# A change to a kernel

A Trainium2 kernel in raw Bass. Each change is traced through the code before it is run; then its result is given, and at the end why.

## The inputs

The reference program's inputs, by name, type and shape:

~~~text
L0_attn_x: float32 [4, 512, 128]
L0_attn_Wq: float32 [128, 128]
L0_attn_bq: float32 [128]
L0_attn_Wk: float32 [128, 128]
L0_attn_bk: float32 [128]
L0_attn_Wv: float32 [128, 128]
L0_attn_bv: float32 [128]
L0_attn_Wo: float32 [128, 128]
L0_attn_bo: float32 [128]
L0_attn_rel_key: float32 [256, 8]
L0_ffn_w_gate: int32 [384, 128]
L0_ffn_w_up: int32 [384, 128]
L0_ffn_w_down: int32 [128, 384]
L1_attn_qW: float32 [4, 32, 32]
L1_attn_qb: float32 [4, 32]
L1_attn_kW: float32 [4, 32, 32]
L1_attn_kb: float32 [4, 32]
L1_attn_vW: float32 [4, 32, 32]
L1_attn_vb: float32 [4, 32]
L1_attn_oW: float32 [4, 32, 32]
L1_attn_ob: float32 [4, 32]
L1_attn_J: float32 [128]
L1_ffn_gate_w: float32 [8, 128]
L1_ffn_w1: float32 [512, 8, 128]
L1_ffn_b1: float32 [8, 512]
L1_ffn_w2: float32 [128, 8, 512]
L1_ffn_b2: float32 [8, 128]
~~~

## The kernel

This version passes the check below. Parts that the changes do not touch are left out, as marked.

~~~python
import numpy as np
import concourse.bass as bass
from concourse import mybir
from contextlib import ExitStack
class Signal:
    def __init__(self, sem, per):
        self.sem, self.per = sem, per
    def at(self, batch, n):
        return batch * self.per + n
def build_sandwich(nc, X, Wq, bq, Wk, bk, Wv, bv, Wo, bo, rel_key, w_gate, w_up, w_down,
                   qW, qb, kW, kb, vW, vb, oW, ob, J, gate_w, w1, b1, w2, b2, out):
    f32, f32r, i32, u32 = mybir.dt.float32, mybir.dt.float32r, mybir.dt.int32, mybir.dt.uint32
# ... lines 13 to 15 left out
    B, S, E = X.shape
    P = 128
    T = S // P
    NREL, D = rel_key.shape
    H = E // D
# ... lines 21 to 24 left out
    NST = S // QS
    SPT = P // QS
    BPT = P // QB
    RR = QB * D
    HID = w_gate.shape[0]
    FT = HID // P
    NF, NE, _ = w1.shape
    MF = NF // P
    GH = 4
    HG = H // GH
    GR = GH * D
    KC = S // P
    NCH = HG * KC * GH
    QD = E // 4
    SCALE = float(D) ** -0.5
    DEQ = 1.0 / 127.0
    LN_EPS, QN_EPS = 1e-5, 1e-6
    MASKED = -1e30
# ... lines 43 to 49 stand in the diff
    assert HO * D == RR == 64 and HO == QB and E == P
    AM, QV, QS_BANK, B7 = 4, 5, 6, 7
    FILLS = {"H": (2, 4, 6, 8), "R": tuple(range(0, 4 * T, 2)),
# ... lines 53 to 58 stand in the diff
        other = [[] for _ in range((B + 2) * SL)]
        def put(r, first, stage, b, n, every=1):
            if 0 <= b < B:
                for k in range(n):
                    other[r * SL + first + k * every].append((stage, b))
        for r in range(B + 2):
            a, f, q = r, r - 1, r - 2
            late = 2 if q >= 1 else 0
            put(r, 0, "Q", q - 1, 5)
            if a < B:
                put(r, 0, "R", a, 4)
            put(r, 0, "A", a - 1, 6)
            put(r, 6, "N", q - 1, 2)
            if a < B:
                put(r, 6 + late, "F", f, 7)
                put(r, 13 + late, "R", a, 4)
                put(r, 17 + late, "F", f, 17)
                put(r, 34 + late, "R", a, 4)
                put(r, 34 + late, "F", f, 1)
                put(r, 38 + late, "F", f, 12)
            else:
                put(r, 6 + late, "F", f, 37)
            if a == 0:
                put(r, 1, "W", 0, 46)
# ... lines 83 to 88 stand in the diff
            if q - 1 == 1:
                put(r, 45, "N", 1, 15)
# ... lines 91 to 97 stand in the diff
        for r in range(B + 2):
            a, q = r, r - 2
            if a < B:
                yield ("A", a)
            for s in range(SL):
                now = [("A", a)] if a < B else []
                quat = [("Q", q)] if 0 <= q < B else []
# ... lines 105 to 122 stand in the diff
        piece = met.get((stage, b), 0)
        met[stage, b] = piece + 1
        if piece in FILLS.get(stage, ()):
            fill_no[stage, b, piece] = len(fill_no)
        if piece in TURNS.get(stage, ()):
            turn_no[stage, b, piece] = len(turn_no)
            if stage == "N" and b < LAST:
# ... lines 130 to 133 left out
    def take(stages, quat_first=False):
        begun = {}
        for stage, b in plan(quat_first):
            if stage in stages:
                if (stage, b) not in begun:
                    begun[stage, b] = stages[stage](b)
                next(begun[stage, b], None)
    ctx = ExitStack()
    with ctx:
        nc.disable_value_cache = True
        def sb(name, shape, dt=f32):
            return ctx.enter_context(nc.sbuf_tensor(name, shape, dt))
        def sem(name):
            return ctx.enter_context(nc.semaphore(name))
        ident = sb("ident", [P, P])
# ... lines 149 to 176 left out
        w1T = sb("w1T", [P, NE, NF])
# ... lines 178 to 180 left out
        b2_sb = sb("b2_sb", [NE, P])
# ... lines 182 to 191 left out
        xnT = sb("xnT", [P, S])
# ... lines 193 to 208 left out
        k_half = sb("k_half", [P, 2, S], f32r)
        q_half = sb("q_half", [P, 2, S], f32r)
        v2_two = sb("v2_two", [P, 2, T, H, D + 1])
        late = sb("late", [P, (SLOTS + 3) * S])
        head_probs = late[:, 0:SLOTS * S].rearrange("p (a s) -> p a s", a=SLOTS)
        outT2 = late[:, SLOTS * S:(SLOTS + 1) * S]
        attn2 = late[:, (SLOTS + 1) * S:(SLOTS + 2) * S].rearrange("p (t e) -> p t e", t=T)
        attnT2 = late[:, (SLOTS + 2) * S:(SLOTS + 3) * S]
        den2 = sb("den2", [P, T, GH])
        moe_h = late[:, 0:2 * MF * S].rearrange("p (a f s) -> p a f s", a=2, f=MF)
        acc = attn2
        gates_T = outT2[0:NE, :].rearrange("p (t s) -> p t s", t=T)
# ... lines 221 to 227 left out
        assert o0 + 3 * P == (SLOTS + 3) * S
        qbias_in = hid[0:1, 0, :].rearrange("a (m w o) -> a m w o", m=4, w=4)
        qbias_row = hid[0:1, 1, :].rearrange("a (m w o) -> a m w o", m=4, w=4)
# ... lines 231 to 237 stand in the diff
        gate_in = sb("gate_in", [NE, P])
        rel_rows = sb("rel_rows", [P, NREL])
        space = probsT[:].rearrange("p t o r i -> p (t o r i)")
# ... lines 241 to 244 left out
        W1, W2, W3 = NF, NF + MF * P, NF + MF * P + MF
        wc = part(4 * (W3 + P)).rearrange("p (a n) -> p a n", a=4)
# ... lines 247 to 250 left out
        yx = part(2 * P).rearrange("p (a n) -> p a n", a=2)
# ... lines 252 to 257 left out
        x_dram = [nc.dram_tensor(f"x_by_expert_{b}", [ROWS, P], f32, kind="Internal").ap() for b in range(LAST)]
        y_dram = [nc.dram_tensor(f"y_by_expert_{b}", [ROWS, P], f32, kind="Internal").ap() for b in range(LAST)]
# ... lines 260 to 262 left out
        top8 = sb("top8", [P, T, 8])
        top_idx = sb("top_idx", [P, T, 8], u32)
        top_idx_f = sb("top_idx_f", [P, T, 8])
        gates = sb("gates", [P, T, NE])
        gates2 = sb("gates2", [P, T, NE])
        top_p = sb("top_p", [P, LAST, T, 2])
# ... lines 269 to 271 left out
        before, all_ones = head_T[:, 0:P], head_T[:, P:2 * P]
# ... lines 273 to 280 left out
        ps = ctx.enter_context(nc.psum_tensor("ps", [P, 8, 512], f32))
# ... lines 282 to 302 left out
        heads_zero = sem("heads_zero")
        b7_full = sem("b7_full")
        b7_free = sem("b7_free")
# ... lines 306 to 322 left out
        attnT_ready = Signal(sem("attnT_ready"), T)
        ge_ready = Signal(sem("ge_ready"), FT)
        qnorm_ready = Signal(sem("qnorm_ready"), 2)
# ... lines 326 to 332 stand in the diff
        outT2_ready = Signal(sem("outT2_ready"), HG)
        turned2_ps = Signal(sem("turned2_ps"), HG)
        attn2_ready = Signal(sem("attn2_ready"), HG)
# ... lines 336 to 338 left out
        gatesT_ps = Signal(sem("gatesT_ps"), 1)
        gatesT_ready = Signal(sem("gatesT_ready"), 1)
        accb_ps = Signal(sem("accb_ps"), 1)
        acc_ready = Signal(sem("acc_ready"), 1)
# ... lines 343 to 360 left out
        hb_ready = Signal(sem("hb_ready"), NT)
        hv_ready = Signal(sem("hv_ready"), NT)
        tanh_ready = Signal(sem("tanh_ready"), NT)
        hx_ready = Signal(sem("hx_ready"), NT)
# ... lines 365 to 367 left out
        y_gathered = [sem(f"y_gathered{b}") for b in range(LAST)]
# ... lines 369 to 374 left out
        def _(sp):
# ... lines 376 to 378 left out
            sp.dma_start(x_all[:, 0, :, :], X[0].rearrange("(t p) e -> p t e", p=P)).then_inc(ld_x, 16)
# ... lines 380 to 387 left out
            for hh in range(2):
                for i in range(QB):
                    sp.dma_start(q_bias_rep[hh * RR + i * D:hh * RR + (i + 1) * D, :],
                                 bq.rearrange("(z c d) -> z d c", z=2, d=D)[hh],
                                 allow_slow_non_contiguous=True).then_inc(ld_bias, 16)
            for b in range(1, B):
                sp.dma_start(x_all[:, b, :, :], X[b].rearrange("(t p) e -> p t e", p=P)).then_inc(ld_x, 16)
# ... lines 395 to 401 left out
            sp.dma_start(b2_sb[:], b2).then_inc(ld_moe, 16)
            sp.dma_start(w1_in, w1.rearrange("(m p) e d -> p m e d", p=P)).then_inc(ld_moe, 16)
            sp.dma_start(w2_in[:], w2).then_inc(ld_moe, 16)
            for m, w in enumerate(MATS):
                for c in range(4):
                    rows = slice(c * QD, (c + 1) * QD)
                    for p0, n, by in ([(0, 4, 1)], [(0, 2, 2), (1, 2, 2)], [(0, 2, 1), (2, 2, 1)],
                                      [(i, 1, 1) for i in range(4)])[c]:
                        w0 = c ^ p0
# ... lines 411 to 450 stand in the diff
                    sp.wait_ge(av_ps.sem, av_ps.at(B, 0))
                    sp.dma_start(b2_rep, b2.rearrange("(a e) d -> a e d", a=1).broadcast_to([P, NE, P])
                                 ).then_inc(ld_b2, 16)
# ... lines 454 to 460 left out
                for j in range(NX):
# ... lines 462 to 464 left out
                    if n >= 0:
                        sp.wait_ge(yx_ready.sem, yx_ready.at(b, n + 1))
                        sp.dma_start(y_dram[b][n * P:(n + 1) * P, :], yx[:, (b * NT + n) % 2, :]
# ... lines 468 to 473 left out
            def sums(b):
# ... lines 475 to 477 left out
                yield
            def all_experts(b):
                for _ in range(NE):
# ... lines 481 to 487 stand in the diff
            done = [0]
            def step(ins):
                done[0] += 1
                ins.then_inc(pool_step, 1)
                pool.wait_ge(pool_step, done[0])
            step(pool.memset(ident[:], 0.0))
            step(pool.affine_select(out=ident[:], in_=ident[:], compare_op=ALU.not_equal, fill=1.0,
# ... lines 495 to 497 left out
            for r in (0, RR):
                m = eighth_mask[r:r + RR, :]
                step(pool.affine_select(out=m, in_=m, compare_op=ALU.is_ge, fill=0.0,
                                        base=0, pattern=[[-D, QB]], channel_multiplier=1))
                step(pool.affine_select(out=m, in_=m, compare_op=ALU.is_ge, fill=0.0,
                                        base=D - 1, pattern=[[D, QB]], channel_multiplier=-1))
# ... lines 504 to 528 left out
            def relative(b):
                for t in range(T):
                    pool.wait_ge(b7_free, fill_no["H", b, 4] + 1)
                    if b * T + t >= 2:
                        pool.wait_ge(scores_ready.sem, scores_ready.at(b, SPT * (t - 1)))
                    pool.tensor_tensor(
# ... lines 535 to 538 left out
                        op=ALU.mult).then_inc(qwide_ready.sem, 1)
                    for _ in range(4):
                        yield
            def attention(b):
# ... lines 543 to 545 left out
                pool.memset(probs[:, :, P:S], 0.0).then_inc(probs_zero.sem, 1)
                yield
            def weights(b):
                for _ in range(45):
                    yield
# ... lines 551 to 557 stand in the diff
                if b == 0:
                    pool.wait_ge(b7_free, fill_no["R", LAST, 4 * T - 2] + 1)
                    pool.memset(all_ones, 1.0)
                    step(pool.memset(before, 1.0))
# ... lines 562 to 567 left out
                for _ in range(RANKED - 2):
                    yield
                if b == LAST:
                    return
                for _ in range(2):
# ... lines 573 to 580 left out
            def by_expert(b):
# ... lines 582 to 599 left out
            def sums(b):
# ... lines 601 to 612 left out
        def copy_pT(eng, copy, o, done, b, n):
# ... lines 614 to 617 left out
            copy(probsT[:, 0:c, o, :, (n % SPT) * QB:(n % SPT + 1) * QB],
                 ps[:, 2 * (n % 2) + o, 0:c * P].rearrange("p (c r i) -> p c r i", r=2 * HO, i=QB)
                 ).then_inc(done.sem, 1)
        def prep_copy(eng, copy, n, done):
# ... lines 622 to 635 left out
            last.then_inc(done, 1)
        @block.scalar
        def _(act):
            def copy(o, i):
                return nc.scalar.activation(o, i, ACT.Copy)
# ... lines 641 to 650 left out
            for r in range(0, P, RR):
                for i in range(QB):
                    c = S - QB - NREL + 1 + i
                    rows = slice(r + i * D, r + (i + 1) * D)
                    act.dma_start(toep[rows, c:c + NREL], rel_rows[rows, :]).then_inc(toep_dma, 16)
# ... lines 656 to 658 left out
            def full(stage, b, piece):
                act.wait_ge(b7_full, fill_no[stage, b, piece] + 1)
            bank7 = ps[:, B7, :]
            def head(b):
# ... lines 663 to 665 left out
                copy(head_T[:], bank7).then_inc(b7_free, 1)
# ... lines 667 to 671 left out
                nc.scalar.activation(qT[:], bank7, ACT.Identity, bias=q_bias[:]).then_inc(b7_free, 1)
# ... lines 673 to 676 left out
                nc.scalar.activation(kT_far_two[:, b % 2, :], bank7, ACT.Identity, bias=far_bias[:]
                                     ).then_inc(b7_free, 1)
# ... lines 679 to 683 left out
                copy(v_two[:, b % 2, :, :, 0:D], bank7.rearrange("p (t h d) -> p t h d", t=T, d=D)
                     ).then_inc(b7_free, 1)
# ... lines 686 to 728 left out
            def ffn(b):
# ... lines 730 to 732 left out
                copy(xnT[:], bank7).then_inc(b7_free, 1)
# ... lines 734 to 747 left out
                copy(xnT[:], bank7).then_inc(b7_free, 1)
                yield
                nc.scalar.preload_act_table_set("natural_log_exp_and_others")
                for w in range(2):
# ... lines 752 to 756 left out
                    nc.scalar.activation(lin_sq, bank7, ACT.Square, bias=qbias_col[:, 1 - w:2 - w]
                                         ).then_inc(b7_free, 1)
# ... lines 759 to 761 left out
                    nc.scalar.activation(lin_sq, bank7, ACT.Ln, bias=eps_col[:]).then_inc(b7_free, 1)
                    act.wait_ge(b7_free, fill_no["F", b, 29 + 4 * w] + 1)
# ... lines 764 to 767 left out
                copy(v2_two[:, b % 2, :, :, 0:D], bank7.rearrange("p (t h d) -> p t h d", t=T, d=D)
                     ).then_inc(b7_free, 1)
                yield
            def quat(b):
                banks = quat_banks(b)
                for i in range(NCH):
                    act.wait_ge(s2_ready.sem, s2_ready.at(b, i + 1))
                    if b * NCH + i >= SLOTS:
                        act.wait_ge(av2_ps.sem, av2_ps.at(b, i // GH - 1))
                    nc.scalar.activation(head_probs[:, i % SLOTS, :], ps[:, banks[i % len(banks)], :], ACT.Exp,
                                         bias=j_bias[:]).then_inc(e2_ready.sem, 1)
                    yield
            def norm(b):
                yield
                full("N", b, 0)
                copy(attnT2, bank7).then_inc(b7_free, 1)
                for _ in range(7):
                    yield
                full("N", b, 7)
                copy(xnT[:], bank7).then_inc(b7_free, 1)
                yield
                yield
# ... lines 790 to 800 stand in the diff
                    n = j - 1
                    if 0 <= n < NT:
                        act.wait_ge(up_ps.sem, up_ps.at(b, n + 1))
                        if b * NT + n >= 3:
# ... lines 805 to 827 stand in the diff
                  "D": all_experts})
        @block.vector
        def _(dve):
            chain = [0]
# ... lines 832 to 835 left out
            def full(stage, b, piece):
                dve.wait_ge(b7_full, fill_no[stage, b, piece] + 1)
            bank7 = ps[:, B7, :]
            def copy(o, i):
                return nc.vector.tensor_copy(o, i)
            nc.vector.memset(ps[:, AM, :], 0.0).then_inc(rep_ready, 1)
            dve.wait_ge(ld_attn, 9 * 16)
            copy(rel_first, rel_in[:, 0:1, :].broadcast_to([P, H, D])).then_inc(rep_ready, 1)
            copy(rel_rep, rel_in[:].unsqueeze(2).broadcast_to([P, NREL // P, QS, D])).then_inc(rep_ready, 1)
            for z in range(2):
                copy(wq_rep[:, :, z, :, :],
                     w_qkvo[:, 0, z * RR:(z + 1) * RR].rearrange("p (c d) -> p c d", d=D)
                     .unsqueeze(2).broadcast_to([P, HO, QB, D])).then_inc(rep_ready, 1)
            dve.wait_ge(rel_copied, 1)
            copy(toep[:, 0:NREL], rel_rows[:, 0:1].broadcast_to([P, NREL])).then_inc(toep_base, 1)
            copy(toep[:, NREL:S], rel_rows[:, NREL - 1:NREL].broadcast_to([P, S - NREL])).then_inc(toep_base, 1)
# ... lines 852 to 891 left out
            def spread_xn(x, no):
                if no in scattered_by:
                    dve.wait_ge(scattered.sem, scattered.at(scattered_by[no], 0))
                for t in range(T):
                    nc.vector.tensor_scalar(xn[:, t, :], x[:, t, :], moments[:, t, 0:1], rstd[:, t:t + 1],
                                            ALU.subtract, ALU.mult).then_inc(xn_ready, 1)
            def add_normed(x, y, no, free):
# ... lines 899 to 908 left out
                if free:
                    carried.then_inc(b7_free, 1)
# ... lines 911 to 918 left out
            def token_tiles(bank):
                return ps[:, bank, :].rearrange("p (t e) -> p t e", t=T)
            def head(b):
                dve.wait_ge(ld_x, 16 * (1 if b == 0 else B))
# ... lines 923 to 927 left out
            def relative(b):
                if b == 0:
                    dve.wait_ge(ld_bias, 2 * QB * 16)
                for t in range(T):
                    for half in range(2):
# ... lines 933 to 944 left out
                        last.then_inc(b7_free, 1)
                        yield
            SIGN = {0: "+---", 1: "+++-", 2: "+-++", 3: "++-+"}
            def weights(b):
                dve.wait_ge(ld_ffn, 3 * 16)
                nc.vector.tensor_scalar(wf_in, wi_in[:], DEQ, None, ALU.mult).then_inc(wf_ready, 1)
                for k in range(NPREP):
# ... lines 952 to 959 left out
                    elif k < 16:
# ... lines 961 to 964 left out
                        nc.vector.tensor_tensor(out=w_quat[:, m, :, :], in0=w_quat[:, m, :, :],
                                                in1=signs[:].unsqueeze(2).broadcast_to([P, 4, QD]),
                                                op=ALU.mult).then_inc(signs_done, 1)
# ... lines 968 to 996 left out
            def divide_tile(b, t):
                dve.wait_ge(turned_ps.sem, turned_ps.at(b, t + 1))
                divide(AM, attn[:].rearrange("p (k g d) -> p k g d", g=GH, d=D),
                       den[:].rearrange("p (k g) -> p k g", g=GH)).then_inc(attn_ready.sem, 1)
# ... lines 1001 to 1026 left out
            def ffn(b):
# ... lines 1028 to 1033 left out
                for f in range(FT):
                    yield
                    dve.wait_ge(ge_ready.sem, ge_ready.at(b, f + 1))
                    nc.vector.scalar_tensor_tensor(out=hid[:, f, :], in0=hid[:, f, :], scalar=1.0,
                                                   in1=bank7, op0=ALU.add, op1=ALU.mult).then_inc(b7_free, 1)
# ... lines 1039 to 1041 left out
                    nc.vector.scalar_tensor_tensor(out=hid[:, f, :], in0=hid[:, f, :], scalar=0.5,
                                                   in1=bank7, op0=ALU.mult, op1=ALU.mult).then_inc(b7_free, 1)
# ... lines 1044 to 1051 left out
                for w, (half, done) in enumerate(((k_half, k_half_ready), (q_half, q_half_ready))):
                    dve.wait_ge(qnorm_ready.sem, qnorm_ready.at(b, w + 1))
                    if b >= 1:
                        for hg in range(HG):
                            spread = (k_spread, q_spread)[w][hg]
                            dve.wait_ge(spread.sem, spread.at(b, 0))
# ... lines 1058 to 1060 left out
                    nc.vector.tensor_tensor(out=half[:, 1, :], in0=lin, in1=half[:, 0, :].bitcast(f32),
                                            op=ALU.subtract).then_inc(done.sem, 1)
                    for _ in range(4):
                        yield
            def quat(b):
                for hg in range(HG):
                    for _ in range(18 if hg == 0 else 14):
                        yield
                    dve.wait_ge(av2_ps.sem, av2_ps.at(b, KC * (hg + 1)))
                    copy(outT2, ps[:, QV, :]).then_inc(outT2_ready.sem, 1)
                    yield
                    yield
                    if hg == 0 and b >= 1:
                        full("N", b - 1, 0)
                    dve.wait_ge(turned2_ps.sem, turned2_ps.at(b, hg + 1))
                    divide(QV, attn2.rearrange("p t (k g d) -> p t k g d", g=GH, d=D)[:, :, hg, :, :],
                           den2[:]).then_inc(attn2_ready.sem, 1)
            def norm(b):
# ... lines 1079 to 1082 left out
                yield from add_normed(x, token_tiles(B7), turn_no["N", b, 7], True)
# ... lines 1084 to 1097 left out
                step(nc.vector.tensor_tensor(out=router[:], in0=router_e[:], in1=per_token(router_s[:, :, 0:1]),
                                             op=ALU.mult))
                carry_wait().then_inc(b7_free, 1)
                for t in range(T):
                    last = nc.vector.max(top8[:, t, :], router[:, t, :])
                step(last)
                carry_wait()
                for t in range(T):
                    last = nc.vector.max_index(top_idx[:, t, :], top8[:, t, :], router[:, t, :])
# ... lines 1107 to 1110 left out
                for j, g in enumerate((gates, gates2)):
# ... lines 1112 to 1114 left out
                if b == LAST:
                    for j, g in enumerate((gates, gates2)):
                        last = nc.vector.tensor_tensor(out=g[:], in0=g[:], in1=per_token(top8[:, :, j:j + 1]),
                                                       op=ALU.mult)
                    step(last)
                    nc.vector.tensor_tensor(out=gates[:], in0=gates[:], in1=gates2[:], op=ALU.add
# ... lines 1121 to 1127 stand in the diff
                yield
                full("N", b, 14)
                found = bank7[:, 0:T * NE].rearrange("p (t e) -> p t e", t=T)
                totals = bank7[:, T * NE:(T + 1) * NE]
                work = router[:].rearrange("p t e -> p (t e)").rearrange("p (e n) -> p e n", e=NE)
                step(nc.vector.tensor_tensor(out=work, in0=totals.unsqueeze(2).broadcast_to([P, NE, S // P]),
                                             in1=steps[:].unsqueeze(1).broadcast_to([P, NE, S // P]), op=ALU.is_gt))
                step(nc.vector.tensor_reduce(n_of, work, axis=AXX, op=ALU.add))
                step(nc.vector.tensor_tensor(out=sums_in, in0=n_of.unsqueeze(1).broadcast_to([P, NE, NE]),
                                             in1=up_to, op=ALU.mult))
                step(nc.vector.tensor_reduce(tiles_to, sums_in, axis=AXX, op=ALU.add))
                step(nc.vector.tensor_tensor(out=n_of, in0=tiles_to, in1=n_of, op=ALU.subtract))
                step(nc.vector.scalar_tensor_tensor(out=rank, in0=n_of.unsqueeze(1).broadcast_to([P, T, NE]),
                                                    scalar=float(P), in1=found, op0=ALU.mult, op1=ALU.add))
                nc.vector.tensor_tensor(out=gates[:], in0=gates[:], in1=rank, op=ALU.mult)
                step(nc.vector.tensor_tensor(out=gates2[:], in0=gates2[:], in1=rank, op=ALU.mult))
                nc.vector.tensor_reduce(row_f[:, :, 0], gates[:], axis=AXX, op=ALU.add).then_inc(b7_free, 1)
# ... lines 1145 to 1150 left out
                nc.vector.tensor_scalar(tile_at[:, b, :], e_of, float(NE - 1), None, ALU.min
                                        ).then_inc(tiles_ready.sem, 1)
                yield
# ... lines 1154 to 1160 stand in the diff
                                                       ).then_inc(hx_ready.sem, 1)
                    if j < NT:
                        dve.wait_ge(xT_ps.sem, xT_ps.at(b, j + 1))
                        copy(xgT[:, (b * NT + j) % 2, :], ps[:, 3, 0:P]).then_inc(xgT_ready.sem, 1)
                    n = j - 3
                    if 0 <= n < NT:
# ... lines 1167 to 1177 stand in the diff
                        nc.vector.scalar_tensor_tensor(out=hv[:, (b * NT + n) % 2, :], in0=hv[:, (b * NT + n) % 2, :],
                                                       scalar=1.0 / GELU_C, in1=hb[:, n % 3, :],
                                                       op0=ALU.add, op1=ALU.mult).then_inc(hv_ready.sem, 1)
                    yield
            def finish(x, y, part_y):
# ... lines 1183 to 1185 left out
                for t in range(T):
                    last = nc.vector.tensor_scalar(part_y[:, t, :], y[:, t, :], moments[:, t, 0:1],
                                                   rstd[:, t:t + 1], ALU.subtract, ALU.mult)
                step(last)
                nc.vector.tensor_tensor(out=x, in0=x, in1=part_y, op=ALU.add).then_inc(x_final.sem, 1)
            def sums(b):
                yield
                dve.wait_ge(y_gathered[b], 16 * 2 * T)
                for t in range(T):
                    last = nc.vector.tensor_scalar(acc_x[:, t, :], y_got[b % 2][:, t, 0, :], top_p[:, b, t, 0:1], None,
                                                   ALU.mult)
                step(last)
                for t in range(T):
                    last = nc.vector.scalar_tensor_tensor(out=acc_x[:, t, :], in0=y_got[b % 2][:, t, 1, :],
                                                          scalar=top_p[:, b, t, 1:2], in1=acc_x[:, t, :],
                                                          op0=ALU.mult, op1=ALU.add)
                step(last)
                yield from finish(x_all[:, b, :, :], acc_x, y_x)
# ... lines 1204 to 1216 stand in the diff
                    yield
                for _ in finish(x_all[:, b, :, :], acc, y_out):
                    pass
                yield
            take({"H": head, "R": relative, "W": weights, "A": attention, "F": ffn, "Q": quat, "N": norm,
                  "X": by_expert, "C": sums, "D": all_experts})
        @block.tensor
        def _(pe):
            mm = nc.tensor.matmul
# ... lines 1226 to 1228 left out
            def fill(stage, b, piece):
                if fill_no[stage, b, piece]:
                    pe.wait_ge(b7_free, fill_no[stage, b, piece])
            def turn(bank, no):
                for t in range(T):
                    pe.wait_ge(xn_ready, T * no + t + 1)
                    last = nc.tensor.transpose(ps[:, bank, t * P:(t + 1) * P], xn[:, t, :], ident[:])
                return last
            def project(bank, w, which, src):
                mm(ps[:, bank, :], bias_pick[:], bias_hl[:, which, :].unsqueeze(1).broadcast_to([P, T, P]),
                   start=True, stop=False, skip_group_check=True)
                for t in range(T):
                    last = mm(ps[:, bank, t * P:(t + 1) * P], src[:, t * P:(t + 1) * P], w,
# ... lines 1242 to 1247 left out
            mm(ps[:, 0, NREL:NREL + 1], rel_first, ident[:, 0:1], start=True, stop=True).then_inc(rel_ps, 1)
            def head(b):
# ... lines 1250 to 1256 left out
                mm(bank7, w_qkvo[:, 0, :], head_T[:], start=True, stop=True).then_inc(b7_full, 1)
# ... lines 1258 to 1260 left out
                mm(bank7, w_qkvo[:, 1, :], head_T[:], start=True, stop=True).then_inc(b7_full, 1)
# ... lines 1262 to 1281 left out
            def weights(b):
# ... lines 1283 to 1313 left out
                mm(ps[:, QV, 0:1], ones[:], j_sum[:], start=True, stop=True).then_inc(bias_ps, 1)
# ... lines 1315 to 1322 left out
                mm(ps[:, 6, P:2 * P], ones[:], row[:, 3, :], start=False, stop=True).then_inc(bias_ps, 1)
# ... lines 1324 to 1326 left out
            def scores(b, n):
                t = n // SPT
                if n % SPT == 0:
                    pe.wait_ge(qwide_ready.sem, qwide_ready.at(b, t + 1))
                    pe.wait_ge(b7_free, fill_no["R", b, 4 * t + 2] + 1)
# ... lines 1332 to 1379 left out
            def attention(b):
# ... lines 1381 to 1383 left out
                def attn_T(t):
                    pe.wait_ge(attn_ready.sem, attn_ready.at(b, t + 1))
                    nc.tensor.transpose(ps[:, AM, 0:P], attn[:], ident[:]).then_inc(attnT_ps.sem, 1)
# ... lines 1387 to 1389 left out
                pe.wait_ge(b7_free, fill_no["H", b, 8] + 1)
# ... lines 1391 to 1416 left out
            def ffn(b):
# ... lines 1418 to 1430 left out
                for f in range(FT):
                    for piece, w in ((7, wgT), (9, wuT)):
                        fill("F", b, piece + 4 * f)
                        mm(bank7, w[:, f * P:(f + 1) * P], xnT[:], start=True, stop=True).then_inc(b7_full, 1)
# ... lines 1435 to 1450 left out
                for piece, w in ((27, 1), (31, 0)):
                    fill("F", b, piece)
                    mm(bank7, wq2[:, w, :], xnT[:], start=True, stop=True).then_inc(b7_full, 1)
# ... lines 1454 to 1456 left out
                    mm(bank7, same_part[:], lin_sq, start=True, stop=True).then_inc(b7_full, 1)
# ... lines 1458 to 1460 left out
                for t in range(T):
                    last = mm(bank7[:, t * P:(t + 1) * P], xnT[:, t * P:(t + 1) * P], wq2[:, 2, :],
# ... lines 1463 to 1465 left out
            def quat(b):
                banks = quat_banks(b)
                R = len(banks)
                pe.wait_ge(b7_free, fill_no["F", b, 35] + 1)
                if b >= 1:
                    pe.wait_ge(e2_ready.sem, e2_ready.at(b, 0))
                if R > 1:
                    pe.wait_ge(pT_dve.sem, pT_dve.at(B, 0))
                    pe.wait_ge(pT_act.sem, pT_act.at(B, 0))
                for i in range(NCH + 5):
                    hg, kc, g = i // (KC * GH), i // GH % KC, i % GH
                    if i < NCH:
                        if i % (KC * GH) == 0:
                            pe.wait_ge(k_spread[hg].sem, k_spread[hg].at(b + 1, 0))
# ... lines 1480 to 1486 stand in the diff
                    if i >= 19 and (i - 19) % (KC * GH) == 0:
                        pe.wait_ge(outT2_ready.sem, outT2_ready.at(b, (i - 19) // (KC * GH) + 1))
                        turn_out(QV, outT2).then_inc(turned2_ps.sem, 1)
                    yield
            def values(b, j):
                hg, kc = j // KC, j % KC
                pe.wait_ge(e2_ready.sem, e2_ready.at(b, GH * (j + 1)))
                if kc == 0 and b + hg:
                    pe.wait_ge(attn2_ready.sem, attn2_ready.at(b, hg))
                for g in range(GH):
                    last = mm(ps[32 * g:32 * g + D + 1, QV, :], v2_two[:, b % 2, kc, hg * GH + g, :],
                              head_probs[:, (GH * j + g) % SLOTS, :], start=(kc == 0), stop=(kc == KC - 1))
                last.then_inc(av2_ps.sem, 1)
            def norm(b):
                fill("N", b, 0)
                pe.wait_ge(attn2_ready.sem, attn2_ready.at(b, HG))
                for t in range(T):
                    last = nc.tensor.transpose(bank7[:, t * P:(t + 1) * P], attn2[:, t, :], ident[:])
# ... lines 1505 to 1507 left out
                fill("N", b, 2)
# ... lines 1509 to 1512 left out
                turn(B7, turn_no["N", b, 7]).then_inc(b7_full, 1)
# ... lines 1514 to 1527 left out
                for t in range(T + 1):
                    o = bank7[:, t * NE:(t + 1) * NE]
                    for u in range(min(t, T)):
                        last = mm(o, all_ones, both[:, u, :], start=(u == 0), stop=(t == T and u == t - 1),
                                  skip_group_check=True)
                    if t < T:
                        last = mm(o, before, both[:, t, :], start=(t == 0), stop=True, skip_group_check=True)
                last.then_inc(b7_full, 1)
                yield
            def by_expert(b):
                for j in range(NX):
                    if j < NT:
# ... lines 1540 to 1542 left out
                        nc.tensor.transpose(ps[:, 3, 0:P], xg[:, j % 3, :], ident[:]).then_inc(xT_ps.sem, 1)
                    n = j - 1
                    if 0 <= n < NT:
                        pe.wait_ge(xgT_ready.sem, xgT_ready.at(b, n + 1))
                        pe.wait_ge(wc_ready.sem, wc_ready.at(b, n + 1))
                        if b * NT + n >= 2:
                            pe.wait_ge(hb_ready.sem, hb_ready.at(b, n - 1))
                        for m in range(MF):
                            last = mm(ps[:, 1 + (b * NT + n) % 2, m * P:(m + 1) * P], wc[:, (b * NT + n) % 4, m * P:(m + 1) * P],
                                      xgT[:, (b * NT + n) % 2, :], start=True, stop=True)
# ... lines 1553 to 1559 stand in the diff
                            last = mm(ps[:, AM, 0:P], hb[:, n % 3, m * P:(m + 1) * P],
                                      wc[:, (b * NT + n) % 4, W1 + m * P:W1 + (m + 1) * P], start=(m == 0), stop=(m == MF - 1))
                        last.then_inc(down_ps.sem, 1)
                    yield
            def all_experts(b):
                def up(e):
                    for m in range(MF):
# ... lines 1567 to 1594 stand in the diff
                        up(e + 1)
                    down(e)
                    yield
            take({"H": head, "R": relative, "W": weights, "A": attention, "F": ffn, "Q": quat, "N": norm,
                  "X": by_expert, "D": all_experts},
                 quat_first=True)
_INS = ['L0_attn_x', 'L0_attn_Wq', 'L0_attn_bq', 'L0_attn_Wk', 'L0_attn_bk', 'L0_attn_Wv', 'L0_attn_bv',
        'L0_attn_Wo', 'L0_attn_bo', 'L0_attn_rel_key', 'L0_ffn_w_gate', 'L0_ffn_w_up', 'L0_ffn_w_down',
        'L1_attn_qW', 'L1_attn_qb', 'L1_attn_kW', 'L1_attn_kb', 'L1_attn_vW', 'L1_attn_vb', 'L1_attn_oW',
        'L1_attn_ob', 'L1_attn_J', 'L1_ffn_gate_w', 'L1_ffn_w1', 'L1_ffn_b1', 'L1_ffn_w2', 'L1_ffn_b2']
def kernel(**inputs):
    import numpy as _np
    import concourse.bacc as _bacc
    from concourse import mybir as _mybir
    from concourse.bass_utils import run_bass_kernel_spmd as _run
# ... lines 1610 to 1620 left out
~~~

## The check

Each version is built for the chip and then run in the instruction-level simulator with its race detector on. The run must end, and the outputs must be finite and agree with the reference within bounds. A version can fail by a data race, a semaphore race, a deadlock, NaN or inf, wrong values, a read of memory that it has not written, or a refusal by the build. The simulator fills memory that was never written with NaN and refuses most reads of bytes that still belong to an earlier tile.

## Change 1, to the kernel above

~~~diff
--- before.py
+++ after.py
@@ -43,7 +43,8 @@
     TWO_PI = 2.0 * np.pi
     GELU_C, GELU_S = 0.044715, float(np.sqrt(2.0 / np.pi))
     NB = 4
-    NUP = 3
+    UP_BANKS, DOWN_BANKS = (0, 5), (6, 7)
+    NUP = len(UP_BANKS)
     SLOTS = 2 * GH
     NT = (2 * S + NE * (P - 1)) // P
     ROWS = NT * P
@@ -53,6 +54,7 @@
              "F": (0, 5, 7, 9, 11, 13, 15, 17, 19, 25, 27, 29, 31, 33, 35), "N": (0, 2, 7, 9, 14)}
     RANKED = 14
     LAST = B - 1
+    BY_GELU = LAST - 1
     NX = NT + 4
     def plan(quat_first=False):
         SL = 2 * NST
@@ -83,6 +85,7 @@
             if a + 1 < B:
                 put(r, 50, "H", a + 1, 10)
                 put(r, 60, "R", a + 1, 4)
+            put(r, 52, "S", f, 1)
             put(r, SL - 1, "S", f, 1)
             if q - 1 == 0:
                 put(r, 52, "N", 0, 15)
@@ -91,7 +94,7 @@
                 put(r, 16, "X", 0, NX, 2)
             if q - 1 == 2:
                 put(r, 8, "N", 2, 15)
-                put(r, 12, "X", 1, NX, 2)
+                put(r, 6, "X", 1, NX, 3)
                 put(r, 24, "C", 0, 1)
                 put(r, 44, "C", 0, 2)
         yield from [("H", 0)] * 10 + [("R", 0)] * 4
@@ -105,18 +108,19 @@
                 yield from quat + now if quat_first else now + quat
                 yield from other[r * SL + s]
         yield from [("Q", LAST)] * 5
-        for k in range(max(NX, RANKED)):
-            if k < RANKED:
-                yield ("N", LAST)
-            if k < NX:
+        for k in range(RANKED):
+            yield ("N", LAST)
+            if k >= RANKED - 2:
                 yield ("X", LAST - 1)
         for k in range(NE):
             yield ("D", LAST)
-            if k in (0, 2, 3):
+            yield from [("X", LAST - 1)] * 3
+            if k in (0, 1, 2):
                 yield ("C", LAST - 2)
-            if k in (1, 4, 5):
+            if k in (6, 7):
                 yield ("C", LAST - 1)
         yield ("D", LAST)
+        yield ("C", LAST - 1)
     TURNS = {"H": (2,), "F": (5, 25), "N": (7,)}
     fill_no, turn_no, met, scattered_by = {}, {}, {}, {}
     for stage, b in plan():
@@ -231,7 +235,7 @@
         j_row, j_turn = hid[0:1, 2, 0:P], hid[0:1, 2, P:2 * P]
         with ExitStack() as shared:
             k_parts = shared.enter_context(nc.sbuf_tensor("k_parts", [P, HG, S], f32r))
-            q_heads = shared.enter_context(nc.sbuf_tensor("q_heads", [P, 2, GH, S], f32r))
+            q_parts = shared.enter_context(nc.sbuf_tensor("q_parts", [P, HG, S], f32r))
         w2_in = sb("w2_in", [P, NE, NF])
         wi_in = sb("wi_in", [P, 3, HID], i32)
         b1_in = sb("b1_in", [NE, NF])
@@ -326,7 +330,7 @@
         k_half_ready = Signal(sem("k_half_ready"), 1)
         q_half_ready = Signal(sem("q_half_ready"), 1)
         k_spread = [Signal(sem(f"k_spread{hg}"), 16 * 4) for hg in range(HG)]
-        q_spread = [Signal(sem(f"q_spread{hg}"), 16 * 4 * GH) for hg in range(HG)]
+        q_spread = [Signal(sem(f"q_spread{hg}"), 16 * 4) for hg in range(HG)]
         s2_ready = Signal(sem("s2_ready"), NCH)
         e2_ready = Signal(sem("e2_ready"), NCH)
         av2_ps = Signal(sem("av2_ps"), HG * KC)
@@ -411,40 +415,27 @@
                         sp.dma_start(w_quat[rows, m, p0:p0 + (n - 1) * by + 1:by, :],
                                      w[w0:w0 + (n - 1) * by + 1:by].rearrange("w d o -> d w o")
                                      ).then_inc(ld_quat, 16)
-            def spread_q(b, hg):
+            def spread_group(b, hg):
+                if b:
+                    sp.wait_ge(s2_ready.sem, s2_ready.at(b - 1, (hg + 1) * GH * KC))
                 for c in range(4):
-                    for g in range(GH):
-                        to = c * GR + g * D
-                        at = hg * GR + g * D
-                        sp.dma_start(q_heads[to:to + D, hg % 2, g, :].bitcast(f32),
-                                     q_half[at:at + D, c % 2, :].bitcast(f32)
-                                     ).then_inc(q_spread[hg].sem, 16)
+                    for half, parts, which, done in ((k_half, k_parts, c // 2, k_spread), (q_half, q_parts, c % 2, q_spread)):
+                        sp.dma_start(parts[c:P:4, hg, :].bitcast(f32),
+                                     half[hg * GR:(hg + 1) * GR, which, :].bitcast(f32)).then_inc(done[hg].sem, 16)
             sp.wait_ge(heads_zero, 1)
             for b in range(LAST):
                 sp.dma_start(x_dram[b].rearrange("(p n) d -> p (n d)", p=P),
-                             q_heads[:].rearrange("p a g s -> p (a g s)")[:, 0:ROWS].bitcast(f32)
+                             q_parts[:].rearrange("p a s -> p (a s)")[:, 0:ROWS].bitcast(f32)
                              ).then_inc(rows_zero, 16)
             def spread(b):
                 if b == 0:
                     sp.wait_ge(rows_zero, 16 * LAST)
-                else:
-                    sp.wait_ge(s2_ready.sem, s2_ready.at(b, 0))
                 sp.wait_ge(k_half_ready.sem, k_half_ready.at(b, 1))
-                for hg in range(HG):
-                    for c in range(4):
-                        sp.dma_start(k_parts[c * GR:(c + 1) * GR, hg, :].bitcast(f32),
-                                     k_half[hg * GR:(hg + 1) * GR, c // 2, :].bitcast(f32)
-                                     ).then_inc(k_spread[hg].sem, 16)
                 sp.wait_ge(q_half_ready.sem, q_half_ready.at(b, 1))
-                for hg in range(2):
-                    spread_q(b, hg)
-                yield
-            def quat(b):
-                for hg in range(2, HG):
-                    for _ in range(17 if hg == 2 else GH * KC):
-                        yield
-                    sp.wait_ge(s2_ready.sem, s2_ready.at(b, (hg - 1) * GH * KC))
-                    spread_q(b, hg)
+                for hg in range(HG - 1):
+                    spread_group(b, hg)
+                yield
+                spread_group(b, HG - 1)
                 yield
             def by_expert(b):
                 if b == 0:
@@ -481,7 +472,7 @@
                     yield
                 store(b)
                 yield
-            take({"S": spread, "Q": quat, "X": by_expert, "C": sums, "D": all_experts})
+            take({"S": spread, "X": by_expert, "C": sums, "D": all_experts})
             sp.wait_ge(x_stored.sem, x_stored.at(B, 0))
         @block.gpsimd
         def _(pool):
@@ -551,7 +542,7 @@
                 pool.wait_ge(prep_dve, NPREP // 2)
                 pool.wait_ge(prep_act, (NPREP + 1) // 2)
                 pool.wait_ge(toep_dma, 16 * 2 * QB)
-                pool.memset(q_heads[:].bitcast(f32), 0.0).then_inc(heads_zero, 1)
+                pool.memset(q_parts[:].bitcast(f32), 0.0).then_inc(heads_zero, 1)
             def norm(b):
                 for _ in range(2):
                     yield
@@ -790,11 +781,13 @@
                 yield
                 act.wait_ge(router_in.sem, router_in.at(b, 1))
                 nc.scalar.activation(router_e[:], router[:], ACT.Exp).then_inc(router_exp.sem, 1)
+                if b == LAST:
+                    nc.scalar.preload_act_table_set("gelu_apprx_tanh_and_others")
                 yield
             def by_expert(b):
                 for j in range(NX):
                     n = j - 2
-                    if 0 <= n < NT:
+                    if 0 <= n < NT and b != BY_GELU:
                         act.wait_ge(hv_ready.sem, hv_ready.at(b, n + 1))
                         nc.scalar.activation(hv[:, (b * NT + n) % 2, :], hv[:, (b * NT + n) % 2, :], ACT.Tanh, scale=GELU_C * GELU_S
                                              ).then_inc(tanh_ready.sem, 1)
@@ -805,23 +798,23 @@
                             act.wait_ge(down_ps.sem, down_ps.at(b, n - 2))
                         for m in range(MF):
                             last = nc.scalar.activation(hb[:, n % 3, m * P:(m + 1) * P],
-                                                        ps[:, 1 + (b * NT + n) % 2, m * P:(m + 1) * P], ACT.Identity,
+                                                        ps[:, 1 + (b * NT + n) % 2, m * P:(m + 1) * P],
+                                                        ACT.Gelu_apprx_tanh if b == BY_GELU else ACT.Identity,
                                                         bias=wc[:, (b * NT + n) % 4, W2 + m:W2 + m + 1])
                         last.then_inc(hb_ready.sem, 1)
                     yield
             def all_experts(b):
-                nc.scalar.preload_act_table_set("gelu_apprx_tanh_and_others")
                 for e in range(NE):
                     if e == 1:
                         act.wait_ge(gatesT_ps.sem, 1)
-                        copy(gates_T, ps[0:NE, 3, :].rearrange("p (t s) -> p t s", t=T)
+                        copy(gates_T, ps[0:NE, DOWN_BANKS[1], :].rearrange("p (t s) -> p t s", t=T)
                              ).then_inc(gatesT_ready.sem, 1)
                     for m in range(MF):
                         n = e * MF + m
                         act.wait_ge(moe_h_ps.sem, n + 1)
                         if e >= 2 and m == 0:
                             act.wait_ge(moe_y_ps.sem, e - 1)
-                        nc.scalar.activation(moe_h[:, e % 2, m, :], ps[:, n % NUP, :], ACT.Gelu_apprx_tanh,
+                        nc.scalar.activation(moe_h[:, e % 2, m, :], ps[:, UP_BANKS[n % NUP], :], ACT.Gelu_apprx_tanh,
                                              bias=b1T[:, m, e:e + 1]).then_inc(moe_h_ready.sem, 1)
                     yield
             take({"H": head, "W": weights, "A": attention, "F": ffn, "Q": quat, "N": norm, "X": by_expert,
@@ -1121,7 +1114,8 @@
                                             ).then_inc(gates_ready.sem, 1)
                     yield
                     return
-                nc.vector.tensor_scalar(top_p[:, b, :, :], top8[:, :, 0:2], 0.5, None, ALU.mult)
+                nc.vector.tensor_scalar(top_p[:, b, :, :], top8[:, :, 0:2], 1.0 if b == BY_GELU else 0.5, None,
+                                        ALU.mult)
                 nc.vector.tensor_tensor(out=both, in0=gates[:], in1=gates2[:], op=ALU.add
                                         ).then_inc(ranked_in.sem, 1)
                 yield
@@ -1154,7 +1148,7 @@
             def by_expert(b):
                 for j in range(NX):
                     n = j - 2
-                    if 0 <= n < NT:
+                    if 0 <= n < NT and b != BY_GELU:
                         dve.wait_ge(tanh_ready.sem, tanh_ready.at(b, n + 1))
                         nc.vector.scalar_tensor_tensor(out=hb[:, n % 3, :], in0=hv[:, (b * NT + n) % 2, :], scalar=1.0,
                                                        in1=hb[:, n % 3, :], op0=ALU.add, op1=ALU.mult
@@ -1167,11 +1161,12 @@
                         dve.wait_ge(down_ps.sem, down_ps.at(b, n + 1))
                         if b * NT + n >= 2:
                             dve.wait_ge(y_stored[(b * NT + n) % 2], 16 * ((b * NT + n) // 2))
-                        nc.vector.scalar_tensor_tensor(out=yx[:, (b * NT + n) % 2, :], in0=wc[:, (b * NT + n) % 4, W3:W3 + P], scalar=2.0,
+                        nc.vector.scalar_tensor_tensor(out=yx[:, (b * NT + n) % 2, :], in0=wc[:, (b * NT + n) % 4, W3:W3 + P],
+                                                       scalar=1.0 if b == BY_GELU else 2.0,
                                                        in1=ps[:, AM, 0:P], op0=ALU.mult, op1=ALU.add
                                                        ).then_inc(yx_ready.sem, 1)
                     n = j - 1
-                    if 0 <= n < NT:
+                    if 0 <= n < NT and b != BY_GELU:
                         dve.wait_ge(hb_ready.sem, hb_ready.at(b, n + 1))
                         step(nc.vector.tensor_tensor(out=hv[:, (b * NT + n) % 2, :], in0=hb[:, n % 3, :], in1=hb[:, n % 3, :],
                                                      op=ALU.mult))
@@ -1204,13 +1199,13 @@
                 yield
             def all_experts(b):
                 dve.wait_ge(accb_ps.sem, 1)
-                copy(acc, token_tiles(3)).then_inc(acc_ready.sem, 1)
+                copy(acc, token_tiles(DOWN_BANKS[1])).then_inc(acc_ready.sem, 1)
                 dve.wait_ge(acc_ready.sem, 1)
                 for e in range(NE):
                     dve.wait_ge(moe_y_ps.sem, e + 1)
                     for t in range(T):
                         last = nc.vector.scalar_tensor_tensor(
-                            out=acc[:, t, :], in0=ps[:, 5 + e % 2, t * P:(t + 1) * P],
+                            out=acc[:, t, :], in0=ps[:, DOWN_BANKS[e % 2], t * P:(t + 1) * P],
                             scalar=gates[:, t, e:e + 1], in1=acc[:, t, :], op0=ALU.mult, op1=ALU.add)
                     last.then_inc(moe_y_used.sem, 1)
                     dve.wait_ge(moe_y_used.sem, e + 1)
@@ -1480,7 +1475,8 @@
                             pe.wait_ge(q_spread[hg].sem, q_spread[hg].at(b + 1, 0))
                         if i >= R:
                             pe.wait_ge(e2_ready.sem, e2_ready.at(b, i - R + 1))
-                        mm(ps[:, banks[i % R], :], k_parts[:, hg, kc * P:(kc + 1) * P], q_heads[:, hg % 2, g, :],
+                        rows = slice(g * GR, (g + 1) * GR)
+                        mm(ps[:, banks[i % R], :], k_parts[rows, hg, kc * P:(kc + 1) * P], q_parts[rows, hg, :],
                            start=True, stop=True).then_inc(s2_ready.sem, 1)
                     if 5 <= i < NCH + 5 and i % GH == 1:
                         values(b, (i - 5) // GH)
@@ -1553,7 +1549,10 @@
                         last.then_inc(up_ps.sem, 1)
                     n = j - 3
                     if 0 <= n < NT:
-                        pe.wait_ge(hx_ready.sem, hx_ready.at(b, n + 1))
+                        if b == BY_GELU:
+                            pe.wait_ge(hb_ready.sem, hb_ready.at(b, n + 1))
+                        else:
+                            pe.wait_ge(hx_ready.sem, hx_ready.at(b, n + 1))
                         if b * NT + n:
                             pe.wait_ge(yx_ready.sem, yx_ready.at(b, n))
                         for m in range(MF):
@@ -1567,28 +1566,31 @@
                         n = e * MF + m
                         if n >= NUP:
                             pe.wait_ge(moe_h_ready.sem, n - NUP + 1)
-                        mm(ps[:, n % NUP, :], w1T[:, e, m * P:(m + 1) * P], xnT[:], start=True, stop=True
+                        mm(ps[:, UP_BANKS[n % NUP], :], w1T[:, e, m * P:(m + 1) * P], xnT[:], start=True, stop=True
                            ).then_inc(moe_h_ps.sem, 1)
                 def down(e):
                     pe.wait_ge(moe_h_ready.sem, (e + 1) * MF)
+                    if e == 1:
+                        pe.wait_ge(acc_ready.sem, 1)
                     if e >= 2:
                         pe.wait_ge(moe_y_used.sem, e - 1)
                     for t in range(T):
                         for m in range(MF):
-                            last = mm(ps[:, 5 + e % 2, t * P:(t + 1) * P],
+                            last = mm(ps[:, DOWN_BANKS[e % 2], t * P:(t + 1) * P],
                                       moe_h[:, e % 2, m, t * P:(t + 1) * P], w2T[:, m, e, :],
                                       start=(m == 0), stop=(m == MF - 1))
                     last.then_inc(moe_y_ps.sem, 1)
                 pe.wait_ge(e2_ready.sem, e2_ready.at(B, 0))
-                pe.wait_ge(hb_ready.sem, hb_ready.at(LAST, 0))
+                pe.wait_ge(attn2_ready.sem, attn2_ready.at(B, 0))
                 up(0)
+                pe.wait_ge(b7_free, fill_no["N", LAST, 9] + 1)
                 pe.wait_ge(gates_ready.sem, 1)
                 for t in range(T):
-                    last = nc.tensor.transpose(ps[0:NE, 3, t * P:(t + 1) * P], gates[:, t, :], ident[:])
+                    last = nc.tensor.transpose(ps[0:NE, DOWN_BANKS[1], t * P:(t + 1) * P], gates[:, t, :], ident[:])
                 last.then_inc(gatesT_ps.sem, 1)
                 pe.wait_ge(gatesT_ready.sem, 1)
                 for t in range(T):
-                    last = mm(ps[:, 3, t * P:(t + 1) * P], gates_T[:, t, :], b2_sb[:], start=True, stop=True)
+                    last = mm(ps[:, DOWN_BANKS[1], t * P:(t + 1) * P], gates_T[:, t, :], b2_sb[:], start=True, stop=True)
                 last.then_inc(accb_ps.sem, 1)
                 for e in range(NE):
                     if e + 1 < NE:
~~~

### Trace

1. The hunks in order:
 - Constants: `UP_BANKS, DOWN_BANKS = (0, 5), (6, 7)`, NUP 3 to 2, `BY_GELU = LAST - 1`.
 - Plan: stage S gets a first slot at 52. X of batch 1 starts at slot 6, every 3 slots. The tail runs 14 N pieces with X(LAST-1) at k = 12 and 13 only. Each D piece in the loop is then followed by three X pieces, and the C pieces move.
 - `q_heads` [P,2,GH,S] becomes `q_parts` [P,HG,S]; `q_spread` goes to 16*4 per batch.
 - SP: `spread_q` becomes `spread_group`, and SP's quat stage is removed.
 - Pool: the memset goes to `q_parts`.
 - ACT: the preload moves into norm, the BY_GELU batch uses Gelu directly, and all_experts uses new banks.
 - DVE: `top_p` scale, skipped tanh steps, `yx` scalar, banks.
 - PE: the scores matmul on 32 rows, the `hb_ready` wait for the BY_GELU batch, new banks and waits in all_experts.

2. Sizes. `HO * D == RR == 64`, P = 128, `E == P`. The rows 32 * g in `values` and the four copies c of GR rows filling 128 partitions give GR = 32, D = 8, H = 16, HG = 4. With T = 4 and S = 512, KC = 4 and NCH = 64. The Q pieces number NCH + 5 = 69 = SL + 5, so SL = 64. The rounds name q - 1 up to 2 and the tail does X(LAST-1), which fits B = 4, LAST = 3, BY_GELU = 2.

3. Does the new layout compute the same scores? `parts[c:P:4, hg, :]` puts half row g*8 + d at partition c + 4*(8g + d) = 32g + 4d + c. Then `rows = slice(g * GR, (g + 1) * GR)` holds exactly head g, all d and all c, with k using c // 2 and q using c % 2 as before. Both operands start at 0, 32, 64 or 96. The sum over 32 rows equals the old sum padded with zeros. The strided partition step sits in dim 0 of a DMA, not of a compute operand. The layout stands.

4. Could two row tiles meet in one PSUM bank? Reuse of `banks[i % R]` waits `e2_ready.at(b, i - R + 1)`, so ACT has read chunk i - R before chunk i writes that bank. The e2 wait closes it.

5. Are `spread_group` and its semaphores consistent? Each group makes four k DMAs and four q DMAs, 64 counts each, and PE waits `k_spread[hg].at(b + 1, 0)` = 64(b + 1). Overwriting waits `s2_ready.at(b - 1, (hg + 1) * GH * KC)`: hg = 0 needs 16 and hg = 3 needs 64. Each group is overwritten only after its last score matmul. F ends by slot 51 and S begins at slot 52. Group 3 goes out at slot 63, and PE needs it at i = 48 of the next round. No cycle appears there.

6. Who writes `q_parts` before the x_dram zeroing reads it? Pool's `pool.memset(q_parts[:].bitcast(f32), 0.0).then_inc(heads_zero, 1)` does, and SP waits `heads_zero`. The view has 2048 columns against ROWS = NT * 128. With NE = 8, which k in (6, 7) fits, NT = (1024 + 1016) // 128 = 15 and ROWS = 1920, which fits. The first spread waits `rows_zero`.

7. Do the D banks collide with X? X uses banks 1, 2, 3 and AM = 4; D uses 0, 5, 6 and 7. Bank 5 is guarded by `attn2_ready.at(B, 0)`, bank 6 by `e2_ready.at(B, 0)`, and bank 7 by `fill_no["N", LAST, 9] + 1`. `down(1)` reuses bank 7 after `acc_ready`. Banks are in order.

8. Does the new interleaving keep the queues of PE and ACT live? `take` issues pieces in plan order on each engine. The tail is now:
 - N pieces 0 to 13, with X(2) pieces j = 0 and j = 1 after the last two;
 - D piece 0;
 - X(2) pieces j = 2, 3, 4;
 - D piece 1, and so on.

 X formerly ended before any D piece.

9. PE, X pieces j = 0 and 1. The up matmuls belong to `n = j - 1`, so j = 0 does none and j = 1 does n = 0. After these, `up_ps` stands at at(2, 1).

10. PE, D piece 0. The generator runs to its first `yield`, which comes after `down(0)`. Before that it issues `up(0)`, the gates transposes with `.then_inc(gatesT_ps.sem, 1)`, and then `pe.wait_ge(gatesT_ready.sem, 1)`. No yield stands between them. PE therefore cannot reach X piece j = 2 until `gatesT_ready` is 1.

11. Who raises `gatesT_ready`? Only ACT's `copy(gates_T, ps[0:NE, DOWN_BANKS[1], :]...).then_inc(gatesT_ready.sem, 1)`, under `if e == 1`. ACT's all_experts yields once per e, so its D piece 0 is e = 0 alone and the copy is in D piece 1. On the ACT queue that lies after X(2) pieces j = 2, 3 and 4.

12. ACT, X piece j = 2, b = 2. The tanh part is skipped because b == BY_GELU. Then n = j - 1 = 1 and `act.wait_ge(up_ps.sem, up_ps.at(b, n + 1))` asks for at(2, 2). The only increment to that value is PE's up for n = 1, in PE's X piece j = 2.

13. The cycle: PE in D piece 0 waits for ACT's copy in D piece 1. ACT in X piece j = 2 waits for PE's X piece j = 2, queued behind PE's D piece 0. Could ACT pass its wait? The ACT queue is strict FIFO, as the Trainium skill says on PSUM, and the wait stands ahead of the copy in ACT's own program. PE's partial reorder window pulls only LDWEIGHTS ahead, per its TensorE page, and the matmuls and waits stay in order. Nothing breaks the cycle.

14. Does ACT get that far? Its D piece 0 needs `moe_h_ps` 1 to MF from `up(0)`; n >= 2 there needs `moe_h_ready` n - 1, which ACT's e = 0 tiles give in turn. That completes. PE's `gates_ready` comes from DVE's norm(LAST), ahead of D on DVE. Both engines reach their blocked waits.

15. The rest, briefly. For batch 2, gelu replaces the tanh form, with `top_p` scale 1.0 and `yx` scalar 1.0 in place of 0.5 and 2.0, which is consistent. PE's `hb_ready.at(b, n + 1)` wait replaces `hx_ready`, and no other batch follows on `hx_ready`. C(LAST-1) still gets three pieces. SP's and pool's X code is partly left out, but neither raises `up_ps` or `gatesT_ready` in printed code.

16. Weighing: layout, spread counts and banks close. The circular wait through `gatesT_ready` and `up_ps.at(2, 2)` is fixed by program order and occurs on every schedule. The forecast is a hang in the tail, with no earlier fault found in the printed lines.

Verdict before the run: it deadlocks (chance of passing: 4 in 100).

### Result

The version deadlocked.

~~~text
DeadlockException: Deadlock detected!
simulate(): machine quiescent with 41 timeline(s) still parked — deadlock:
  Core 0: PE waits for ACT, ACT waits for PE.
  Core 0: PE is stuck at I-13862 (Matmult, kernel.py:1593): gatesT_ready (Sem168) is 0 and must be >= 1. ACT I-46
~~~

## Trying a fix

Steps 10 to 13 already found this: PE's stop at `gatesT_ready` 0, required 1, is the wait of step 10. ACT's own line is cut after "I-46". The copy must lie in ACT's piece 0, after the activations that let `up(0)` finish; `up(1)` must not need piece 1 either.

~~~diff
--- before.py
+++ after.py
@@ -806,8 +806,4 @@
             def all_experts(b):
                 for e in range(NE):
-                    if e == 1:
-                        act.wait_ge(gatesT_ps.sem, 1)
-                        copy(gates_T, ps[0:NE, DOWN_BANKS[1], :].rearrange("p (t s) -> p t s", t=T)
-                             ).then_inc(gatesT_ready.sem, 1)
                     for m in range(MF):
                         n = e * MF + m
@@ -817,4 +813,8 @@
                         nc.scalar.activation(moe_h[:, e % 2, m, :], ps[:, UP_BANKS[n % NUP], :], ACT.Gelu_apprx_tanh,
                                              bias=b1T[:, m, e:e + 1]).then_inc(moe_h_ready.sem, 1)
+                    if e == 0:
+                        act.wait_ge(gatesT_ps.sem, 1)
+                        copy(gates_T, ps[0:NE, DOWN_BANKS[1], :].rearrange("p (t s) -> p t s", t=T)
+                             ).then_inc(gatesT_ready.sem, 1)
                     yield
             take({"H": head, "W": weights, "A": attention, "F": ffn, "Q": quat, "N": norm, "X": by_expert,
@@ -1562,6 +1562,6 @@
                     yield
             def all_experts(b):
-                def up(e):
-                    for m in range(MF):
+                def up(e, part=slice(None)):
+                    for m in range(MF)[part]:
                         n = e * MF + m
                         if n >= NUP:
@@ -1594,6 +1594,8 @@
                 last.then_inc(accb_ps.sem, 1)
                 for e in range(NE):
+                    if e:
+                        up(e, slice(NUP, None))
                     if e + 1 < NE:
-                        up(e + 1)
+                        up(e + 1, slice(NUP))
                     down(e)
                     yield
~~~

ACT now finishes e = 0 and copies inside piece 0. With MF above 2, `up(1)` would next need `moe_h_ready` MF + 1, raised only in ACT's piece 1, so PE now prefetches NUP tiles and issues the rest in the next piece. `moe_h_ps` keeps its order and count. Every printed D wait is then met by an equal or earlier piece. The remaining risk is a fault in left-out X or C code, which the hang could hide. Chance of passing: 77 in 100.

The patched version gave wrong values.

~~~text
output 0 (4, 512, 128): relative error 7.481e-02 (under 2e-2 is asked for); farthest at (2, 285, 107): 10.218305587768555 for 5.152348041534424
~~~

### A second try, on top of the first

The run now ends, so the first cause and patch held; a fault that the hang hid shows in batch 2, the `LAST - 1` batch, with 10.218 for 5.152. Change 1 moved its last C piece behind the ninth D piece. On DVE, `sums(2)` takes pieces at k = 6, k = 7 and the end. Left-out lines of `finish` likely compute `moments` and `rstd`, with a `yield` between them. The ninth D piece runs `finish` for batch 3 whole, overwriting both, so batch 2 is normalised with batch 3's statistics. Both raise the one `x_final`, now also out of batch order. The old plan ended C first. Putting C's last piece before that D piece cures both; separate statistics would leave `x_final` unordered.

~~~diff
--- before.py
+++ after.py
@@ -120,6 +120,6 @@
             if k in (6, 7):
                 yield ("C", LAST - 1)
+        yield ("C", LAST - 1)
         yield ("D", LAST)
-        yield ("C", LAST - 1)
     TURNS = {"H": (2,), "F": (5, 25), "N": (7,)}
     fill_no, turn_no, met, scattered_by = {}, {}, {}, {}
~~~

C of batch 2 now takes its second and third pieces with no D piece between them, and `x_final` rises in batch order. It adds no cycle: the 19 X pieces, two before D and three after each D piece, end at k = 5, before C begins, and C waits for no printed D signal. C of batch 1 spans only X pieces and the D loop, neither of which writes `moments` in printed lines. Left-out buffer overlays remain the risk. Chance of passing: 87 in 100.

The patched version passed the check.

The runs confirm that the hang and batch 2's wrong values are gone; the patched version was not run on a chip. The swap alone separates the last two runs; the overwrite rests on a guess at `finish`'s left-out `yield`. The split of `up` was not tested alone. It gives up prefetching `up(e + 1)` beyond NUP tiles; the rest of change 1's plan, layout and banks stays.

## Why change 1 failed

The rule for the hang is in the code: `take` issues each engine's pieces in plan order, so a wait must be met by an increment before which the other engine does not wait, directly or through a third engine, for work that stands behind the first wait. An increment in an earlier piece is the simple case. The kernel before the change had the copy in ACT's D piece 1, one piece later than PE's wait, and passed, because no X piece of batch 2 stood between ACT's D pieces. The PSUM page adds that ScalarE's queue is strict FIFO. Before the change all X pieces of that batch came before any D piece, which protected both the gates copy and `up(1)`.

The hang hid a second fault, in the order of D against C. A generator that yields between writing a shared buffer and reading it must not have another writer's piece placed in that gap. Where a wait on a count shared by batches is meant for one batch, another batch's increment must not be able to satisfy it first. The earlier plan gave C its last piece before the ninth D piece, which keeps both rules. The result, wrong values and no race, points to the first of the two as the one broken here.

A chip would hang too at the first fault: the programs themselves wait in a circle.

The trace in hindsight. Steps 10 to 13 decided the hang.

Step 10's list leaves out `up(1)`, which also precedes the first `yield`, so a second cycle, present as MF = 512 // 128 = 4 is above 2, was missed. Step 15 counts three pieces for C(LAST-1) but does not ask where the third falls: after the ninth D piece, and the second run ended in wrong values for that batch.

Step 6 fits NE = 8 to `k in (6, 7)`; the input list gives it, by `NF, NE, _ = w1.shape`. Step 7's bank 6 rests on the unprinted body of `quat_banks`. The patched version keeps the new layout and banks, so the simulator raised no objection to them; that settles nothing about the chip.

To carry over. When a plan starts to interleave stages that formerly ran one after the other, cut each engine's generator at its `yield`s. Check that every wait's increment lies in an earlier piece on the other engine, or, if it lies in the same or a later one, that nothing ahead of it there waits for work behind the first wait. Check also that no piece placed in a gap overwrites a buffer that the paused stage still relies on, or raises a shared count so that it satisfies first a wait meant for the paused stage.
